# A change to a kernel

A Trainium2 kernel in raw Bass. Each change is traced through the code before it is run; then its result is given, and at the end why.

## The inputs

From the reference program:

~~~python
kernel_name = 'mk_macaron_d1_jaxref_r8_235b13'
~~~

The reference program's inputs, by name, type and shape:

~~~text
L0_attn_x: float32 [8, 512, 128]
L0_attn_Wq: float32 [128, 1024]
L0_attn_Wk: float32 [128, 1024]
L0_attn_Wv: float32 [128, 1024]
L0_attn_Wproj: float32 [1024, 128]
L0_attn_q_rms_w: float32 [64]
L0_attn_k_rms_w: float32 [64]
L0_attn_omega: float32 [16]
L0_attn_u: float32 [16, 64]
L0_ffn_W1: float32 [512, 128]
L0_ffn_b1: float32 [512]
L0_ffn_W2: float32 [128, 512]
L0_ffn_b2: float32 [128]
L0_ffn_scale: float32 []
~~~

## The kernel

This version passes the check below. Parts that the changes do not touch are left out, as marked.

~~~python
import math
from contextlib import ExitStack
import concourse.bass as bass
from concourse import mybir
ALU = mybir.AluOpType
ACT = mybir.ActivationFunctionType
AX = mybir.AxisListType
F32 = mybir.dt.float32
F16 = mybir.dt.float16
BF16 = mybir.dt.bfloat16
P = 128
LN_EPS = 1e-5
RMS_EPS = 1e-5
U_EPS = 1e-6
W_UP = 64.0
QKV_UP = 16.0
MASKED = -60000.0
EXP_SET = "natural_log_exp_and_others"
LAST, THIS, NEXT = -1, 0, 1
ORDER = {
    "tensor": {
        "lead": [
# ... lines 23 to 272 left out
UNITS = {"m": 2, "h": 4, "out": 1, "qk": 1, "gl": 1, "gr": 1, "t": 2, "a": 3, "nm": 1, "v": 1, "wp": 1, "yx": 1}
RING = (4, 5, 6, 7)
def units_of(s):
    if s[0] == "zt":
        return 2 if s[1] == "att" else 1
    return UNITS.get(s[0], 0)
def slopes_of(heads):
    start = 2.0 ** (-2.0 ** (-(math.log2(heads) - 3)))
    return [start * start ** i for i in range(heads)]
def macaron(nc: bass.Bass, x, Wq, Wk, Wv, Wproj, q_rms_w, k_rms_w, omega, u, W1, b1, W2, b2, scale, out):
    B, T, C = x.shape
    H, D = u.shape
    HD = H * D
    F = W1.shape[0]
    TB = T // P
    FB = F // P
    NP = H // 2
    HH = H // 2
    QH = H // 4
    RPT = P // FB
    LO_ROW = 32
    FIRST = 1
    GROW = 64
    MROW = 96
    assert C == P and T == 512 and F == 512 and D == 64 and H == 16 and B >= 3
    REGION = {0: (0, 512), 1: (512, 384), 3: (896, 128), 2: (1024, 256)}
    SCOLS = 1280
    SBANK = [((0,), 0, 512), ((1, 3), 512, 512), ((2,), 1024, 256)]
    with ExitStack() as ctx:
        def sb(name, shape, dt=F32):
            return ctx.enter_context(nc.sbuf_tensor(name, shape, dt))
        def sem(name):
            return ctx.enter_context(nc.semaphore(name))
        ps = ctx.enter_context(nc.psum_tensor("ps", [P, 8, 512], F32))
        Y_BANK = 3
        ident = sb("ident", [P, P])
        ident16 = sb("ident16", [P, P], F16)
        causal_row = sb("causal_row", [P, T], F16)
        causal_t16 = sb("causal_t16", [P, P], F16)
        rms_eps = sb("rms_eps", [P, 1])
        ln_eps = sb("ln_eps", [P, 1])
        half = sb("half", [P, H])
        jcol = sb("jcol", [P, TB])
        w1s = sb("w1s", [P, F])
        w2s = sb("w2s", [P, F])
        wqkv_h = sb("wqkv_h", [P, 3 * HD], F16)
        wqkv_l = sb("wqkv_l", [P, 3 * HD], F16)
        wp_h = sb("wp_h", [P, NP, C], F16)
        wp_l = sb("wp_l", [P, NP, C], F16)
        wu = sb("wu", [P, H])
        wu_h = sb("wu_h", [P, H], F16)
        wu_l = sb("wu_l", [P, H], F16)
        b1c = sb("b1c", [P, FB])
        b2ld = sb("b2ld", [LO_ROW + 1, C])
        b2cut = sb("b2cut", [LO_ROW + 1, C], F16)
        b2rows = sb("b2rows", [LO_ROW + 1, TB, C], F16)
        ones = sb("ones", [LO_ROW + 1, P], F16)
        sc = sb("sc", [P, 1])
        sc_up = sb("sc_up", [P, 1])
        qw = sb("qw", [P, 1])
        kw = sb("kw", [P, 1])
        qws = sb("qws", [P, 1])
        kws = sb("kws", [P, 1])
        om = sb("om", [P, H])
        om_e = sb("om_e", [P, H])
        om_n = sb("om_n", [P, H])
        slopes = sb("slopes", [P, H])
        u16 = sb("u16", [H, D])
        kw16 = sb("kw16", [H, D])
        usq = sb("usq", [H, D])
        un = sb("un", [H, 1])
        ones32 = sb("ones32", [H, P])
        x_in = sb("x_in", [P, TB, C])
        x_1 = sb("x_1", [P, TB, C])
        x_att = sb("x_att", [P, TB, C])
        x_2 = sb("x_2", [P, TB, C])
        x_out = sb("x_out", [P, TB, C])
        NORMS = ("a", "att", "c")
        stats = {n: sb(f"stats_{n}", [P, TB, 6]) for n in NORMS}
        mv = {n: sb(f"mv_{n}", [P, TB, 2]) for n in NORMS}
        lnv = {n: sb(f"lnv_{n}", [P, TB]) for n in NORMS}
        rstd = {n: sb(f"rstd_{n}", [P, TB]) for n in NORMS}
        shift = {n: sb(f"shift_{n}", [P, TB]) for n in NORMS}
        z = {n: sb(f"z_{n}", [P, TB, C]) for n in ("a", "att")}
        zt_h = {n: sb(f"zt_h_{n}", [P, T], F16) for n in ("a", "att")}
        zt_l = {n: sb(f"zt_l_{n}", [P, T], F16) for n in ("a", "att")}
        z["c"], zt_h["c"], zt_l["c"] = z["a"], zt_h["a"], zt_l["a"]
        ROWS = 32
        z_hl = sb("z_hl", [2 * ROWS, C], F16)
        sel = sb("sel", [2 * ROWS, 2 * FB, P], F16)
        od = sb("od", [P, 2 * FB])
        weff = sb("weff", [P, 2, F])
        w2_h = sb("w2_h", [P, F], F16)
        w_l = sb("w_l", [P, 2, F], F16)
        hid = sb("hid", [P, FB, T])
        hid_l = sb("hid_l", [P, FB, T], F16)
        sq = sb("sq", [P, 4, 512])
        ss = sb("ss", [P, 2, 2, TB, QH])
        ssl = sb("ssl", [P, 2, 2, TB, QH])
        rs = sb("rs", [P, 2, 2, TB, QH])
        qkn = sb("qkn", [P, 2, 4, 2, T // 2])
        UPPER, LOWER = (2, 1), (0, 3)
        v_buf = sb("v_buf", [P, 2 * TB * H * (D + 1)], F16)
        v_hl = v_buf[:, :].rearrange("p (a t h n) -> p a t h n", a=2, t=TB, h=H)
        qk1 = sb("qk1", [P, 4, 2, 2, 2, T], F16)
        qk2 = sb("qk2", [P, 4, 2, 2, 2, T], F16)
        lg = sb("lg", [P, TB, HH])
        lga = sb("lga", [P, TB, HH])
        lge = sb("lge", [P, TB, HH])
        lgl = sb("lgl", [P, TB, HH])
        lgp = sb("lgp", [P, TB, HH])
        softplus = sb("softplus", [P, TB, HH])
        gate = sb("gate", [P, TB, 2, HH])
        omr = sb("omr", [P, H])
        omj = sb("omj", [P, TB, 2, H])
        zero = sb("zero", [P, TB, 2, HH])
        gt = sb("gt", [P, TB, 4, HH], F16)
        gtt = sb("gtt", [4 * HH, T], F16)
        maxima = sb("maxima", [P, TB, H], F16)
        masked = sb("masked", [P, len(RING), T], F16)
        nmt = sb("nmt", [QH, T], F16)
        pt = sb("pt", [P, 2, SCOLS])
        pt_l = sb("pt_l", [P, 2, SCOLS], F16)
        rden = sb("rden", [P, TB])
        ytok = sb("ytok", [P, 2, TB, 2 * D])
        ytt = sb("ytt", [P, 2, 2, TB * P], F16)
        y_hl = sb("y_hl", [P, 2, 2, T], F16)
        qkn16 = qkn[:, :, :, :, :].bitcast(F16)
        flat = qk2[:, :, :, :, :, :].rearrange("p f n j i t -> p (f n j i t)").bitcast(F32)
        q2_flat, k2_flat = flat[:, 0:H * T // 2], flat[:, H * T // 2:H * T]
        w1_h = weff[:, 0, :].bitcast(BF16)[:, 1::2]
        hid_h = hid[:, :, :].bitcast(BF16)[:, :, 1::2]
        pt_h = pt[:, :, :].bitcast(BF16)[:, :, 1::2]
        wld = q2_flat[:, 0:3 * HD]
        wqk_ld = wld[:, 0:2 * HD].rearrange("p (q j n) -> p q j n", q=4, j=2)
        uk = q2_flat[:, 3 * HD:4 * HD]
        wpl = k2_flat[:, 0:NP * C].rearrange("p (a n) -> p a n", a=NP)
        def pair_of(p):
            return p // 4 * 4 + p % 2 * 2 + p // 2 % 2
        def head_of(h):
            return 2 * pair_of(h // 2) + h % 2
        def head(t, j, h):
            return t[:, h // QH, h % 2, j, h % QH // 2, :]
        def q1(h):
            return head(qk1, 1, h)
        def k1(h):
            return head(qk1, 0, h)
        def q2(h):
            return head(qk2, 0, h)
        def k2(h):
            return head(qk2, 1, h)
        def tokens(qd, t):
            return qkn[:, qd % 2, t // 2 * 2:t // 2 * 2 + 2, :, (t % 2) * P:(t % 2 + 1) * P]
        def of_heads(t):
            return t.rearrange("p (h d) -> p h d", d=D)
        def weight_pieces(w):
            return [w[:, i * HD:(i + 1) * HD] for i in range(3)]
# ... lines 430 to 473 left out
        s_mrow = sem("s_mrow")
        s_var = {n: sem(f"s_var_{n}") for n in NORMS}
        s_lnv = {n: sem(f"s_lnv_{n}") for n in NORMS}
        s_rstd = {n: sem(f"s_rstd_{n}") for n in NORMS}
        s_shift = {n: sem(f"s_shift_{n}") for n in NORMS}
        s_z = {n: sem(f"s_z_{n}") for n in NORMS}
        s_zt_h = {n: sem(f"s_zt_h_{n}") for n in NORMS}
        s_z_h = {n: sem(f"s_z_h_{n}") for n in ("a", "c")}
        s_z_l = {n: sem(f"s_z_l_{n}") for n in ("a", "c")}
# ... lines 483 to 509 left out
        s_y = sem("s_y")
        s_y_h = sem("s_y_h")
        s_y_l = sem("s_y_l")
        s_last_y_h = sem("s_last_y_h")
        s_y_turned = [sem(f"s_y_turned{i}") for i in range(2)]
        block = ctx.enter_context(nc.Block())
        def row_of(a):
            return a.rearrange("(o n) -> o n", o=1)
        parts = [("lead", -1), ("first", 0), *(("body", b) for b in range(1, B - 1)), ("final", B - 1), ("tail", B)]
        first_unit, units = {}, 0
        for name, b in parts:
            for s in ORDER["tensor"][name]:
                first_unit[(*s[:-1], b + s[-1])] = units
                units += units_of(s)
        class Part:
            def __init__(self, b):
                self.b = b
            def unit(self, stage, i=0):
                n = first_unit[(*stage[:-1], self.b + stage[-1])] + i
                return n % len(RING), n // len(RING)
            def bank(self, stage, i=0):
                return ps[:, RING[self.unit(stage, i)[0]], :]
            def room(self, eng, stage, i=0):
                r, uses = self.unit(stage, i)
                if uses > 0:
                    eng.wait_ge(work_taken[r], uses)
            def full(self, eng, stage, i=0):
                r, uses = self.unit(stage, i)
                eng.wait_ge(work_full[r], uses + 1)
            def taken(self, eng, stage, i=0, then=None):
                r, uses = self.unit(stage, i)
                if then is None or self.unit(then)[0] != r:
                    eng.wait_ge(work_taken[r], uses + 1)
            def filled_by(self, ins, stage, i=0):
                ins.then_inc(work_full[self.unit(stage, i)[0]], 1)
            def taken_by(self, ins, stage, i=0):
                ins.then_inc(work_taken[self.unit(stage, i)[0]], 1)
        def run(order, do):
            for name, b in parts:
                part = Part(b)
                for s in order[name]:
                    if s[0] in do:
                        do[s[0]](part, s, b + s[-1], *s[1:-1])
        def uses(b, qd):
            return (b * 4 + qd) // 2 + 1
        def place_upper(eng, qd, n):
            eng.dma_start(qk1[0:D, qd, n, :, :, :], qkn16[n * D:(n + 1) * D, qd % 2, 1:3, :, :]).then_inc(s_upper[qd % 2], 16)
        def place_lower(eng, qd, n):
            eng.dma_start(qk2[D:P, qd, n, :, :, :], qkn16[n * D:(n + 1) * D, qd % 2, 0:2, :, :]).then_inc(s_low[qd % 2], 16)
            eng.dma_start(qk2[0:D, qd, n, :, :, :], qkn16[n * D:(n + 1) * D, qd % 2, 2:4, :, :]).then_inc(s_low[qd % 2], 16)
        def shared(n, b):
            return (n, b) in (("a", 0), ("c", B - 1))
        def alone(n, b):
            return shared(n, b) or (n, b) == ("att", 0)
        def masked_by_dve(b, ib):
            return b > 0
        def attended(b):
            return x_in if b == B - 1 else x_2
        def shifts(n, b):
            return b + 1 if n == "c" else b
        shared_heads = (B - 1) * H
        def exponentials_low(eng, n, j):
            if n < shared_heads:
                eng.wait_ge(s_pt_l, n * 3 + j + 1)
            elif j == 1:
                eng.wait_ge(s_pt_l_dve, n - shared_heads + 1)
            else:
                eng.wait_ge(s_pt_l, shared_heads * 3 + (n - shared_heads) * 2 + (1 if j == 0 else 2))
        def pool_weights(n, b):
            return 2 * b - (1 if n == "a" and b > 0 else 0)
        @block.sync
        def _(sp):
            sp.dma_start(x_in[:, :, :], x[0].rearrange("(t p) c -> p t c", p=P)).then_inc(s_x, 16)
            sp.dma_start(w1ld, W1.rearrange("(a p) n -> p a n", p=P)).then_inc(s_wffn, 16)
            sp.dma_start(w2ld, W2).then_inc(s_wffn, 16)
            sp.dma_start(u16[:, :], u).then_inc(s_u, 16)
            sp.dma_start(kw16[:, :], row_of(k_rms_w).broadcast_to([H, D])).then_inc(s_u, 16)
            sp.dma_start(b1c[:, :], b1.rearrange("(a p) -> p a", p=P),
                         allow_slow_non_contiguous=True).then_inc(s_wffn, 16)
            for at in (0, LO_ROW):
                sp.dma_start(b2ld[at:at + 1, :], row_of(b2)).then_inc(s_wffn, 16)
            sp.dma_start(sc[:, :], row_of(scale).broadcast_to([P, 1])).then_inc(s_wffn, 16)
            sp.dma_start(om[:, :], row_of(omega).broadcast_to([P, H])).then_inc(s_wffn, 16)
            def load_weights(part, s, b):
                for f in range(2):
                    for j, w in enumerate((Wq, Wk)):
                        for q in range(2):
                            heads = w.rearrange("p (f i q n) -> p f q i n", f=2, i=2, q=2)[:, f, q, :, :]
                            sp.dma_start(wqk_ld[:, 2 * f + q, j, :].rearrange("p (i n) -> p i n", i=2), heads).then_inc(s_wqk[f], 16)
                sp.dma_start(wld[:, 2 * HD:3 * HD], Wv).then_inc(s_wvo, 16)
                sp.dma_start(wpl, Wproj.rearrange("(a p) n -> p a n", p=P)).then_inc(s_wvo, 16)
                for n in range(2):
                    sp.dma_start(qw[n * D:(n + 1) * D, :], q_rms_w.rearrange("(p o) -> p o", o=1)).then_inc(s_unit, 16)
                    sp.dma_start(kw[n * D:(n + 1) * D, :], k_rms_w.rearrange("(p o) -> p o", o=1)).then_inc(s_unit, 16)
            def constant_rows(part, s, b):
                sp.wait_ge(s_q1_zero, 4)
                sp.dma_start(qk1[D:P, :, :, 0, :, :], qk1[D:P, :, :, 1, :, :]).then_inc(s_k1_zero, 16)
                sp.wait_ge(s_k1_zero, 16)
                sp.wait_ge(s_rows16, 1)
                for at, j, rows in ((GROW, 1, slice(0, 4)), (MROW, 0, slice(4, 5))):
                    n = rows.stop - rows.start
                    sp.dma_start(qk1[at:at + n, :, :, j, :, :].rearrange("p q n i t -> p (q n) (i t)"),
                                 rows16[rows, :, :].rearrange("p i t -> p (i t)").unsqueeze(1).broadcast_to([n, 8, 2 * T])
                                 ).then_inc(s_rows, 16)
            def load_x(part, s, b, n):
                if n == "a" and b > 0:
                    sp.wait_ge(s_var["att"], b)
                    sp.dma_start(x_in[:, :, :], x[b].rearrange("(t p) c -> p t c", p=P)).then_inc(s_x, 16)
            def place_operands(part, s, b, qd):
                if b == 0 and qd == 0:
                    sp.wait_ge(s_wv_lo, 1)
                    sp.wait_ge(s_wp_lo, 1)
                both = range(1) if b == 0 and qd < 2 else range(2)
                sp.wait_ge(s_hi, b * H + (qd + 1) * QH)
                for n in both:
# ... lines 625 to 632 left out
            def turn_y(part, s, b, p):
                if p == 0 and b > 0:
                    part.full(sp, ("wp", 3, s[-1] - 1))
                if p >= 2 and p % 2 == 0:
                    part.full(sp, ("wp", p // 2 - 1, s[-1]))
                sp.wait_ge(s_y_l, b * NP + p + 1)
                sp.dma_start_transpose(y_hl[:, p % 2, :, :].rearrange("p a (t n) -> p (a t) n", n=P),
                                       ytt[:, p % 2, :, :].rearrange("p a n -> p (a n)")).then_inc(s_y_turned[p % 2], 16)
            def max_rows(part, s, b, qd):
                part.taken(sp, s)
                for n in range(2):
                    sp.dma_start(qk1[MROW:MROW + 1, qd, n, 1, :, :], nmt[n::2, :]).then_inc(s_mrow, 16)
            def store(part, s, b, n):
                if n == "c":
                    part.taken(sp, ("out", *s[1:]))
                    sp.dma_start(out[b].rearrange("(t p) c -> p t c", p=P), x_out[:, :, :]).then_inc(s_out, 16)
# ... lines 649 to 651 left out
        def _(pool):
# ... lines 653 to 657 left out
            g.iota(jcol[:, :], [[P, TB]], base=-(T // 2), channel_multiplier=1,
                   allow_small_or_imprecise_dtypes=True).then_inc(s_const, 1)
            g.iota(icol, [[-1, T]], base=T // 2, channel_multiplier=0,
                   allow_small_or_imprecise_dtypes=True).then_inc(s_icol, 1)
            for t, n in ((rms_eps, RMS_EPS), (ln_eps, LN_EPS), (half, 0.5)):
                g.memset(t[:, :], n).then_inc(s_const, 1)
            for h, s in enumerate(slopes_of(H)):
                last = g.memset(slopes[:, h:h + 1], s)
            last.then_inc(s_const, 1)
# ... lines 667 to 676 left out
            def clear_rows(part, s, b):
                pool.wait_ge(s_z["a"], TB)
                for qd in range(4):
                    g.memset(qk1[:, :, :, :, :, :].bitcast(F32)[:, qd, :, 1, :, :], 0.0).then_inc(s_q1_zero, 1)
            def length_of_u(part, s, b):
                pool.wait_ge(s_usq, 1)
                g.tensor_tensor(un[:, :], un[:, :], half[0:H, 0:1], ALU.pow).then_inc(s_unorm, 1)
            def diagonal_u(part, s, b):
                pool.wait_ge(s_u_unit, 1)
                pool.wait_ge(s_const, 13)
                g.tensor_tensor(udiag[:, :, :], usq[:, :].unsqueeze(1).broadcast_to([H, H, D]),
                                ident[0:H, 0:H].unsqueeze(2).broadcast_to([H, H, D]), ALU.mult).then_inc(s_udiag, 1)
            def exponentials_lo(part, s, b, h):
                n = b * H + h
                if n >= 2:
                    pool.wait_ge(s_pv, n - 1)
                for j, (_, col, width) in enumerate(SBANK):
                    if n >= shared_heads and j == 1:
                        continue
# ... lines 696 to 698 left out
            def y_lo(part, s, b, p):
                pool.wait_ge(s_y_h, b * NP + p + 1)
                g.tensor_tensor(ytt[:, p % 2, 1, :], ytok[:, p % 2, :, :].rearrange("p t n -> p (t n)"), ytt[:, p % 2, 0, :],
                                ALU.subtract).then_inc(s_y_l, 1)
            def weights_lo(part, s, b, n):
                part.taken(pool, s, 0)
                g.tensor_tensor(w_l[:, 0, :], weff[:, 0, :], w1_h, ALU.subtract).then_inc(s_w_l[n], 1)
                if not shared(n, b):
                    pool.wait_ge(s_w2_h[n], b + 1)
                    g.tensor_tensor(w_l[:, 1, :], weff[:, 1, :], w2_h[:, :], ALU.subtract).then_inc(s_w_l[n], 1)
            def hidden_lo(part, s, b, n):
                if shared(n, b):
                    return
                for r in range(FB):
                    part.taken(pool, s, r)
                    g.tensor_tensor(hid_l[:, r, :], hid[:, r, :], hid_h[:, r, :], ALU.subtract).then_inc(s_hid_l[n], 1)
            def over_rms(part, s, b, qd, th):
                pool.wait_ge(s_rs, (b * 4 + qd) * 2 + th + 1)
                for t in (2 * th, 2 * th + 1):
                    qk = tokens(qd, t).rearrange("p j i (h n) -> p j i h n", n=D)
                    r = rs[:, :, qd % 2, t, :].rearrange("p j (i h) -> p j i h", h=2)
                    g.tensor_tensor(qk, qk, r.unsqueeze(4).broadcast_to([P, 2, 2, 2, D]), ALU.mult).then_inc(s_qkn, 1)
# ... lines 721 to 734 left out
            def value_weights_lo(part, s, b):
                pool.wait_ge(s_z["att"], TB)
                pool.wait_ge(s_w_up, 1)
                g.tensor_tensor(weight_pieces(wqkv_l)[2], weight_pieces(wld)[2], weight_pieces(wqkv_h)[2],
                                ALU.subtract).then_inc(s_wv_lo, 1)
            def out_weights_lo(part, s, b):
                pool.wait_ge(s_wp_up, 1)
                g.tensor_tensor(wp_l[:, :, :], wpl, wp_h[:, :, :], ALU.subtract).then_inc(s_wp_lo, 1)
# ... lines 743 to 745 left out
        def _(act):
# ... lines 747 to 749 left out
            def select_rows(part, s, b):
                for at in (0, ROWS):
                    first = at + FIRST
                    even = ident[at:at + ROWS, first:first + 4 * FB].rearrange("p (r two) -> p r two", two=2)[:, :, 0:1]
                    a.activation(sel[at:at + ROWS, :, :], even.broadcast_to([ROWS, 2 * FB, P]), ACT.Copy).then_inc(s_sel, 1)
            def setup(part, s, b):
                act.wait_ge(s_omn, 1)
                a.activation(om_e[:, :], om_n[:, :], ACT.Exp).then_inc(s_oml, 1)
                act.wait_ge(s_oml, 1)
                a.activation(om_n[:, :], om_e[:, :], ACT.Ln, bias=1.0).then_inc(s_oml, 1)
            def qkv_weights(part, s, b, i):
                act.wait_ge(*((s_wqk[i], 64) if i < 2 else (s_wvo, 32)))
                a.activation(weight_pieces(wqkv_h)[i], weight_pieces(wld)[i], ACT.Copy, scale=QKV_UP).then_inc(s_w_hi, 1)
                if i == 2:
                    a.activation(weight_pieces(wld)[i], weight_pieces(wld)[i], ACT.Copy, scale=QKV_UP).then_inc(s_w_up, 1)
            def out_weights(part, s, b):
                act.wait_ge(s_wvo, 32)
                a.activation(wp_h[:, :, :], wpl, ACT.Copy, scale=W_UP).then_inc(s_wp_hi, 1)
                a.activation(wpl, wpl, ACT.Copy, scale=W_UP).then_inc(s_wp_up, 1)
            def zt_hi(part, s, b, n):
                width = T // units_of(s)
                for i in range(units_of(s)):
                    part.full(act, s, i)
                    if shared(n, b):
                        act.wait_ge(s_od[n], b + 1)
                    a.activation(zt_h[n][:, i * width:(i + 1) * width], part.bank(s, i)[:, 0:width],
                                 ACT.Copy).then_inc(s_zt_h[n], 1)
            def w2_hi(part, s, b, n):
                part.taken(act, s, 1)
                a.activation(w2_h[:, :], weff[:, 1, :], ACT.Copy).then_inc(s_w2_h[n], 1)
            def gelu_table(part, s, b, n):
                act.preload_act_table_set("gelu_and_others")
            def gelu(part, s, b, n):
                for r in range(FB):
                    part.full(act, s, r)
                    part.taken_by(a.activation(hid[:, r, :], part.bank(s, r), ACT.Gelu, bias=b1c[:, r:r + 1],
                                               scale=1.0 / W_UP), s, r)
                if (n, b) != ("c", B - 1):
                    act.preload_act_table_set(EXP_SET)
            def take_qk(part, s, b, qd, t):
                if t == 0 and b * 4 + qd >= 2:
                    act.wait_ge(s_upper[qd % 2], (uses(b, qd) - 1) * 32)
                    act.wait_ge(s_low[qd % 2], (uses(b, qd) - 1) * 64)
                blk = (b * 4 + qd) * TB + t
                part.full(act, s)
                if blk >= 4:
                    act.wait_ge(s_sqsum, blk - 3)
                a.activation(sq[:, blk % 4, :], part.bank(s), ACT.Square).then_inc(s_sq, 1)
                part.taken_by(a.activation(tokens(qd, t), part.bank(s).rearrange("p (j i n) -> p j i n", j=2, i=2), ACT.Copy), s)
            def inverse_rms(part, s, b, qd, th):
                n = (b * 4 + qd) * 2 + th + 1
                def two(t):
                    return t[:, :, qd % 2, 2 * th:2 * th + 2, :].rearrange("p j t m -> p j (t m)")
                act.wait_ge(s_sqsum, n * 2)
                a.activation(two(ssl), two(ss), ACT.Ln, bias=rms_eps[:, :],
                             scale=1.0 / (D * QKV_UP * QKV_UP)).then_inc(s_ssl, 1)
                act.wait_ge(s_ssl, n)
                a.activation(two(rs), two(ssl), ACT.Exp, scale=-0.5).then_inc(s_rs, 1)
            def inverse_root(part, s, b, n):
                act.wait_ge(s_var[n], b + 1)
                a.activation(lnv[n][:, :], mv[n][:, :, 1], ACT.Ln, bias=ln_eps[:, :]).then_inc(s_lnv[n], 1)
                act.wait_ge(s_lnv[n], b + 1)
                a.activation(rstd[n][:, :], lnv[n][:, :], ACT.Exp, scale=-0.5).then_inc(s_rstd[n], 1)
            def normalize(part, s, b, n):
                if alone(n, b):
                    return
                src = {"a": x_in, "att": x_1, "c": attended(b)}[n]
                act.wait_ge(s_shift[n], shifts(n, b))
                for t in range(TB):
                    a.activation(z[n][:, t, :], src[:, t, :], ACT.Identity, bias=shift[n][:, t:t + 1],
                                 scale=rstd[n][:, t:t + 1]).then_inc(s_z[n], 1)
                    if t == 0 and n != "att":
                        a.activation(z_hl[0:ROWS, :], src[0:ROWS, 0, :], ACT.Identity, bias=shift[n][0:ROWS, 0:1],
                                     scale=rstd[n][0:ROWS, 0:1]).then_inc(s_z_h[n], 1)
            def gate_softplus(part, s, b, hf):
                part.taken(act, ("gl", *s[1:]))
                a.activation(lga[:, :, :], lg[:, :, :], ACT.Abs, scale=1.0 / W_UP).then_inc(s_lga, 1)
                act.wait_ge(s_lga, b * 2 + hf + 1)
                a.activation(lge[:, :, :], lga[:, :, :], ACT.Exp, scale=-1.0).then_inc(s_lge, 1)
                a.activation(lgp[:, :, :], lg[:, :, :], ACT.Relu, scale=1.0 / W_UP).then_inc(s_lgp, 1)
                act.wait_ge(s_lge, b * 2 + hf + 1)
                a.activation(lgl[:, :, :], lge[:, :, :], ACT.Ln, bias=1.0).then_inc(s_lgl, 1)
            def hi_parts(part, s, b, p):
                if b == 0 and p == 0:
                    act.wait_ge(s_prepared, 1)
                for j, w in enumerate((qws, kws)):
                    part.full(act, s, j)
                    a.activation(qkn16[:, p // 2 % 2, UPPER[j], p % 2, :], part.bank(s, j), ACT.Identity, scale=w[:, :]).then_inc(s_hi, 1)
            def place_odd_heads(part, s, b, qd):
                if b == 0 and qd < 2:
                    if qd == 0:
                        act.wait_ge(s_k1_zero, 16)
                        act.wait_ge(s_wv_lo, 1)
                        act.wait_ge(s_wp_lo, 1)
                    act.wait_ge(s_hi, (qd + 1) * QH)
                    place_upper(act, qd, 1)
                    part.taken(act, ("t", 2 * qd + 1, s[-1]), 1)
                    place_lower(act, qd, 1)
            def v_hi(part, s, b, j, t):
                part.full(act, s)
                a.activation(v_hl[:, 0, t, j * HH:(j + 1) * HH, 0:D], part.bank(s).rearrange("p (h n) -> p h n", n=D),
                             ACT.Copy).then_inc(s_v_h, 1)
            def exponentials(part, s, b, h):
                n = b * H + h
                if n >= 2:
                    act.wait_ge(s_pv, n - 1)
                for j, (_, col, width) in enumerate(SBANK):
                    if n >= 2:
                        exponentials_low(act, n - 2, j)
                    act.wait_ge(s_s_ps, n * 3 + j + 1)
                    c = slice(col, col + width)
                    a.activation(pt[:, h % 2, c], ps[:, j, 0:width], ACT.Exp).then_inc(s_exp, 1)
            def take_max_rows(part, s, b, qd):
                part.full(act, s)
                g = b * 4 + qd
                if g > 0:
                    act.wait_ge(s_mrow, g * 32)
                part.taken_by(a.activation(nmt[:, :], part.bank(s)[0:QH, :].bitcast(F16)[:, 0:T], ACT.Copy, scale=-1.0), s)
            def y_hi(part, s, b, p):
                n = b * NP + p
                act.wait_ge(s_y, 2 * n + 2)
                if n >= 2:
                    act.wait_ge(s_y_turned[p % 2], n // 2 * 16)
                a.activation(ytt[:, p % 2, 0, :], ytok[:, p % 2, :, :].rearrange("p t n -> p (t n)"), ACT.Copy).then_inc(s_y_h, 1)
            def last_y_hi(part, s, b):
                part.full(act, ("wp", NP // 2 - 2, s[-1]))
                part.full(act, s)
                a.activation(y_hl[:, 1, 0, :], part.bank(s), ACT.Copy).then_inc(s_last_y_h, 1)
# ... lines 878 to 881 left out
        def _(pe):
            pe.wait_ge(s_const, 13)
            def setup(part, s, b):
                pe.wait_ge(s_wffn, 16 * 7)
                for r in range(FB):
                    pe.transpose(ps[:, 0, r * P:(r + 1) * P], w1ld[:, r, :], ident[:, :]).then_inc(s_w12_ps, 1)
                for r in range(FB):
                    pe.transpose(ps[:, 1, r * P:(r + 1) * P], w2ld[:, r * P:(r + 1) * P], ident[:, :]).then_inc(s_w12_ps, 1)
            def product(dst, ah, al, bh, bl, first=True, last=True):
                pe.matmul(dst, ah, bh, start=first, stop=False)
                pe.matmul(dst, ah, bl, start=False, stop=False)
                return pe.matmul(dst, al, bh, start=False, stop=last)
            def turn(part, s, src):
                part.room(pe, s)
                for t in range(TB):
                    mm = pe.transpose(part.bank(s)[:, t * P:(t + 1) * P], src(t), ident[:, :])
                part.filled_by(mm, s)
            def zt(part, s, b, n):
                blocks = TB // units_of(s)
                for i in range(units_of(s)):
                    part.room(pe, s, i)
                    for t in range(blocks):
                        pe.wait_ge(s_z[n], b * TB + blocks * i + t + 1)
                        mm = pe.transpose(part.bank(s, i)[:, t * P:(t + 1) * P], z[n][:, blocks * i + t, :], ident[:, :])
                    part.filled_by(mm, s, i)
            def spread_even_tokens(part, s, b, n):
# ... lines 908 to 910 left out
                for i in range(2):
                    part.room(pe, s, i)
                    for r in range(FB):
                        mm = pe.matmul(part.bank(s, i)[:, r * C:(r + 1) * C], sel[:, i * FB + r, :], z_hl[:, :],
                                       start=True, stop=True)
                    part.filled_by(mm, s, i)
            def hidden(part, s, b, n):
                pe.wait_ge(s_w_l[n], pool_weights(n, b) + 1)
                part.taken(pe, ("zt", *s[1:]), 0, then=s)
                for r in range(FB):
                    c = slice(r * P, (r + 1) * P)
                    part.room(pe, s, r)
                    part.filled_by(product(part.bank(s, r), w1_h[:, c], w_l[:, 0, c], zt_h[n][:, :], zt_l[n][:, :]), s, r)
            def ffn_out(part, s, b, n):
                if shared(n, b):
                    pe.wait_ge(s_w_l_dve, 1 if n == "a" else 2)
                else:
                    pe.wait_ge(s_w_l[n], pool_weights(n, b) + 2)
                if b == 0 and n == "a":
                    pe.wait_ge(s_b2, 1)
                part.room(pe, s)
                pe.matmul(part.bank(s), ones[:, :], b2rows[:, :, :].rearrange("p t c -> p (t c)"), start=True, stop=False)
                for r in range(FB):
                    if shared(n, b):
                        pe.wait_ge(s_hid_l_dve, r + 1 + (0 if n == "a" else FB))
                    else:
                        pe.wait_ge(s_hid_l[n], (shifts(n, b) - 1) * FB + r + 1)
                    w = slice(r * P, (r + 1) * P)
# ... lines 939 to 952 left out
            def project_v(part, s, b, j, t):
                if b == 0 and t == 0:
                    pe.wait_ge(s_wv_lo, 1)
                w = slice(2 * HD + j * 512, 2 * HD + j * 512 + 512)
                c = slice(t * P, (t + 1) * P)
                part.room(pe, s)
                part.filled_by(product(part.bank(s), zt_h["att"][:, c], zt_l["att"][:, c], wqkv_h[:, w], wqkv_l[:, w]), s)
# ... lines 960 to 969 left out
            def gate_rows(part, s, b, hf):
                pe.wait_ge(s_gt, b * 2 + hf + 1)
                part.room(pe, s)
                for t in range(TB):
                    mm = pe.transpose(part.bank(s)[0:4 * HH, :].bitcast(F16)[:, t * P:(t + 1) * P],
                                      gt[:, t, :, :].rearrange("p r h -> p (r h)"), ident16[:, :])
                part.filled_by(mm, s)
            def turn_heads(part, s, b, p):
                pe.wait_ge(s_qkn, (b * 4 + p // 2 + 1) * TB)
                for j in range(2):
                    part.room(pe, s, j)
                    for t in range(TB):
                        mm = pe.transpose(part.bank(s, j)[:, t * P:(t + 1) * P],
                                          tokens(p // 2, t)[:, j, p % 2, :], ident[:, :])
                    part.filled_by(mm, s, j)
            def max_scores(part, s, b, h):
# ... lines 986 to 989 left out
                pe.wait_ge(s_gates[qd % 2], uses(b, qd) * 32)
                for i, blocks in enumerate(((3,), (2, 0), (1,))):
                    part.room(pe, s, i)
                    for ib in blocks:
                        keys = (ib + 1) * P
                        col = 384 if len(blocks) == 2 and ib == 0 else 0
                        dst = part.bank(s, i)[:, col:col + keys]
                        by_dve = masked_by_dve(b, ib)
                        mm = pe.matmul(dst, q1(h)[0:MROW, ib * P:keys], k1(h)[0:MROW, 0:keys], start=True, stop=by_dve)
                        if not by_dve:
                            mm = pe.matmul(dst[:, ib * P:keys], ident16[:, :], causal_row[:, T - P:T], start=False, stop=True)
                    part.filled_by(mm, s, i)
            def turn_max(part, s, b, qd):
                part.taken(pe, ("a", qd * QH + QH - 1, s[-1]), 2, then=s)
                part.room(pe, s)
                for t in range(TB):
                    mm = pe.transpose(part.bank(s)[0:QH, :].bitcast(F16)[:, t * P:(t + 1) * P],
                                      maxima[:, t, qd * QH:(qd + 1) * QH], ident16[:, :])
                part.filled_by(mm, s)
            def scores(part, s, b, h):
                n = b * H + h
                if h % QH == 0:
                    pe.wait_ge(s_mrow, (b * 4 + h // QH + 1) * 32)
                    pe.wait_ge(s_low[h // QH % 2], uses(b, h // QH) * 64)
                for j, (blocks, first, _) in enumerate(SBANK):
                    if n > 0:
                        pe.wait_ge(s_exp, (n - 1) * 3 + j + 1)
                    for kb in blocks:
                        col, width = REGION[kb]
                        dst = ps[:, j, col - first:col - first + width]
                        keys = slice(kb * P, kb * P + P)
                        pe.matmul(dst, k1(h)[:, keys], q1(h)[:, kb * P:T], start=True, stop=False)
                        pe.matmul(dst, k2(h)[:, keys], q2(h)[:, kb * P:T], start=False, stop=False)
                        mm = pe.matmul(dst[:, 0:P], ident16[:, :], causal_t16[:, :], start=False, stop=True)
                    mm.then_inc(s_s_ps, 1)
            def weighted(part, s, b, h):
                n = b * H + h
                pe.wait_ge(s_exp, (n + 1) * 3)
                for j in ((2,) if n < shared_heads else (1, 2)):
                    exponentials_low(pe, n, j)
                if n == 0:
                    for t in range(TB):
                        part.taken(pe, ("v", 0, t, s[-1]))
                else:
                    pe.wait_ge(s_y, n)
                for ib in range(TB):
                    dst = ps[:, Y_BANK, ib * (D + 1):(ib + 1) * (D + 1)]
                    for kb in range(ib + 1):
                        col = REGION[kb][0] + (ib - kb) * P
# ... lines 1039 to 1042 left out
            def turn_last_y(part, s, b):
                pe.wait_ge(s_y, 2 * NP * B)
                part.room(pe, s)
                for t in range(TB):
                    mm = pe.transpose(part.bank(s)[:, t * P:(t + 1) * P], ytok[:, 1, t, :], ident[:, :])
                part.filled_by(mm, s)
            def spread_u(part, s, b):
                pe.wait_ge(s_setup, 1)
                pe.wait_ge(s_udiag, 1)
                for f in range(2):
                    mm = pe.matmul(ps[:, f, :], ones32[:, :], udiag[:, :, :].rearrange("p h d -> p (h d)")[:, f * 512:(f + 1) * 512],
                                   start=True, stop=True)
                mm.then_inc(s_ub, 1)
            def keep_clock(part, s, b, at, n):
                if at > 1:
                    pe.wait_ge(s_exp, H * B * 3)
                for _ in range(n):
                    pe.matmul(ps[:, 2, :], ident16[:, :], causal_t16[:, :].unsqueeze(1).broadcast_to([P, TB, P]), start=True, stop=True)
            def project_out(part, s, b, i):
                last = b == B - 1 and i == NP // 2 - 1
                pe.wait_ge(s_y_turned[0], (b * NP // 2 + i + 1) * 16)
                if last:
                    part.taken(pe, ("yx", s[-1]))
                else:
                    pe.wait_ge(s_y_turned[1], (b * NP // 2 + i + 1) * 16)
                if b == 0:
# ... lines 1069 to 1080 left out
        def _(dve):
            d = nc.vector
            steps = {"n": 0}
            def link(ins):
                steps["n"] += 1
                ins.then_inc(dve_step, 1)
                dve.wait_ge(dve_step, steps["n"])
            d.memset(v_hl[:, 0, :, :, D:D + 1], 1.0)
# ... lines 1089 to 1095 left out
            def setup(part, s, b):
                dve.wait_ge(s_wffn, 16 * 7)
                dve.wait_ge(s_rows16, 1)
                link(d.tensor_scalar(om_e[:, :], om[:, :], -1.0, None, ALU.mult))
                d.tensor_tensor(om_n[:, :], om[:, :], om_e[:, :], ALU.min).then_inc(s_omn, 1)
                d.tensor_scalar(sc_up[:, :], sc[:, :], W_UP, None, ALU.mult)
                dve.wait_ge(s_w12_ps, 2 * FB)
                d.tensor_scalar(w1s[:, :], ps[:, 0, :], W_UP, None, ALU.mult)
                d.tensor_scalar(w2s[:, :], ps[:, 1, :], W_UP, None, ALU.mult).then_inc(s_setup, 1)
            def bias_rows(part, s, b):
                dve.wait_ge(s_wffn, 16 * 7)
                top, low = slice(0, 1), slice(LO_ROW, LO_ROW + 1)
                d.tensor_scalar(b2rows[top, :, :], b2ld[top, :].unsqueeze(1).broadcast_to([1, TB, C]), W_UP, None, ALU.mult)
                link(d.tensor_scalar(b2cut[low, :], b2ld[low, :], W_UP, None, ALU.mult))
                d.scalar_tensor_tensor(b2rows[low, :, :], b2ld[low, :].unsqueeze(1).broadcast_to([1, TB, C]), W_UP,
                                       b2cut[low, :].unsqueeze(1).broadcast_to([1, TB, C]), ALU.mult, ALU.subtract).then_inc(s_b2, 1)
            def qkv_weights(part, s, b, i):
                dve.wait_ge(s_w_hi, i + 1)
                d.scalar_tensor_tensor(weight_pieces(wqkv_l)[i], weight_pieces(wld)[i], QKV_UP, weight_pieces(wqkv_h)[i],
                                       ALU.mult, ALU.subtract).then_inc(s_w_lo, 1)
            def gate_factors():
                dve.wait_ge(s_oml, 2)
                for hf in range(2):
                    r = slice(hf * HH, (hf + 1) * HH)
                    ins = d.scalar_tensor_tensor(omr[:, r], om[:, r], 0.0,
                                                 om_n[:, r], ALU.max, ALU.add)
                link(ins)
                dve.wait_ge(s_const, 13)
                link(d.tensor_tensor(omr[:, :], omr[:, :], slopes[:, :], ALU.mult))
                d.tensor_copy(omj[:, :, 0, :], omr[:, :].unsqueeze(1).broadcast_to([P, TB, H]))
                d.tensor_tensor(omj[:, :, 1, :], omr[:, :].unsqueeze(1).broadcast_to([P, TB, H]),
                                jcol[:, :].unsqueeze(2).broadcast_to([P, TB, H]), ALU.mult)
            def squares_of_u(part, s, b):
                dve.wait_ge(s_u, 32)
                link(d.tensor_tensor(usq[:, :], u16[:, :], u16[:, :], ALU.mult))
                d.tensor_reduce(un[:, :], usq[:, :], AX.X, ALU.add).then_inc(s_usq, 1)
            def unit_u(part, s, b):
                dve.wait_ge(s_unorm, 1)
                d.tensor_tensor(usq[:, :], u16[:, :], kw16[:, :], ALU.mult)
                link(d.tensor_scalar(un[:, :], un[:, :], U_EPS, None, ALU.max))
                link(d.reciprocal(un[:, :], un[:, :]))
                d.scalar_tensor_tensor(usq[:, :], usq[:, :], W_UP / math.sqrt(D), un[:, :].broadcast_to([H, D]), ALU.mult,
                                       ALU.mult).then_inc(s_u_unit, 1)
            def gate_weights(part, s, b):
                dve.wait_ge(s_unit, 64)
                d.tensor_scalar(qws[:, :], qw[:, :], 1.0 / (math.sqrt(D) * QKV_UP), None, ALU.mult)
                d.tensor_scalar(kws[:, :], kw[:, :], 1.0 / QKV_UP, None, ALU.mult)
                dve.wait_ge(s_ub, 1)
                for f in range(2):
                    dve.wait_ge(s_wqk[f], 64)
                    def pairs(t):
                        return t.rearrange("p (i q n) -> p q i n", i=2, q=2)
                    ins = d.tensor_tensor(pairs(uk[:, f * 512:(f + 1) * 512]),
                                          wqk_ld[:, 2 * f:2 * f + 2, 1, :].rearrange("p q (i n) -> p q i n", i=2),
                                          pairs(ps[:, f, :]), ALU.mult)
                link(ins)
                for hf in range(2):
                    ins = d.tensor_reduce(wu[:, hf * HH:(hf + 1) * HH], of_heads(uk[:, hf * 512:(hf + 1) * 512]), AX.X, ALU.add)
                link(ins)
                link(d.tensor_copy(wu_h[:, :], wu[:, :]))
                d.tensor_tensor(wu_l[:, :], wu[:, :], wu_h[:, :], ALU.subtract).then_inc(s_prepared, 1)
                dve.wait_ge(s_prepared, 1)
            def statistics(part, s, b, n):
                src = {"a": x_in, "att": x_1, "c": attended(b)}[n]
                if n == "a":
                    dve.wait_ge(s_x, (b + 1) * 16)
                for t in range(TB):
                    ins = d.bn_stats(stats[n][:, t, :], src[:, t, :])
                link(ins)
                for t in range(TB):
                    ins = d.bn_aggr(mv[n][:, t, :], stats[n][:, t, :])
                ins.then_inc(s_var[n], 1)
            def mean_shift(part, s, b, n):
                dve.wait_ge(s_rstd[n], b + 1)
                if alone(n, b):
                    src = {"a": x_in, "att": x_1, "c": attended(b)}[n]
                    for t in range(TB):
                        d.tensor_scalar(z[n][:, t, :], src[:, t, :], mv[n][:, t, 0:1], rstd[n][:, t:t + 1], ALU.subtract,
                                        ALU.mult).then_inc(s_z[n], 1)
                        if t == 0 and n != "att":
                            d.tensor_scalar(z_hl[0:ROWS, :], src[0:ROWS, 0, :], mv[n][0:ROWS, 0, 0:1], rstd[n][0:ROWS, 0:1],
                                            ALU.subtract, ALU.mult).then_inc(s_z_h[n], 1)
                    return
                d.scalar_tensor_tensor(shift[n][:, :], mv[n][:, :, 0], -1.0, rstd[n][:, :], ALU.mult,
                                       ALU.mult).then_inc(s_shift[n], 1)
            def first_rows_lo(part, s, b, n):
                dve.wait_ge(s_z[n], b * TB + 1)
                dve.wait_ge(s_z_h[n], b + 1)
                d.tensor_tensor(z_hl[ROWS:2 * ROWS, :], z[n][0:ROWS, 0, :], z_hl[0:ROWS, :], ALU.subtract).then_inc(s_z_l[n], 1)
            def first_rows(part, s, b):
                first_rows_lo(part, s, b, "a")
            def zt_lo(part, s, b, n):
                width = T // units_of(s)
                if (n, b) == ("a", 0):
                    dve.wait_ge(s_setup, 1)
                if n != "att" and (n, b) != ("a", 0):
                    first_rows_lo(part, s, b, n)
                for i in range(units_of(s)):
                    c = slice(i * width, (i + 1) * width)
                    part.full(dve, s, i)
                    if not shared(n, b):
                        dve.wait_ge(s_zt_h[n], b * units_of(s) + i + 1)
                    if n != "att":
                        odd = part.bank(s, i)[:, FIRST + 1:FIRST + 1 + 4 * FB].rearrange("p (r two) -> p r two", two=2)[:, :, 0]
                        d.tensor_scalar(od[:, :], odd, sc_up[:, :], None, ALU.mult).then_inc(s_od[n], 1)
                    if shared(n, b):
                        return
                    part.taken_by(d.tensor_tensor(zt_l[n][:, c], part.bank(s, i)[:, 0:width], zt_h[n][:, c], ALU.subtract), s, i)
            def adapted_weights(part, s, b, n):
                dve.wait_ge(s_od[n], b + 1)
                part.full(dve, s, 0)
                for r in range(FB):
                    c = slice(r * C, (r + 1) * C)
                    ins = d.scalar_tensor_tensor(weff[:, 0, c], part.bank(s, 0)[:, c], od[:, r:r + 1], w1s[:, c], ALU.mult,
                                                 ALU.add)
                part.taken_by(ins, s, 0)
                if shared(n, b):
                    turned = ("zt", *s[1:])
                    dve.wait_ge(s_zt_h[n], b + 1)
                    part.taken_by(d.tensor_tensor(zt_l[n][:, :], part.bank(turned), zt_h[n][:, :], ALU.subtract), turned)
                part.full(dve, s, 1)
                for r in range(FB):
                    def part_of(w):
                        return w.rearrange("p (k r q) -> p k r q", k=FB, r=FB)[:, :, r, :]
                    even = part.bank(s, 1)[:, r * C:(r + 1) * C].rearrange("p (q k) -> p k q", k=FB)
                    ins = d.scalar_tensor_tensor(part_of(weff[:, 1, :]), even, od[:, FB + r:FB + r + 1], part_of(w2s[:, :]),
                                                 ALU.mult, ALU.add)
                part.taken_by(ins, s, 1)
                if (n, b) == ("a", 0):
                    gate_factors()
                if shared(n, b):
                    dve.wait_ge(s_w2_h[n], b + 1)
                    d.tensor_tensor(w_l[:, 1, :], weff[:, 1, :], w2_h[:, :], ALU.subtract).then_inc(s_w_l_dve, 1)
            def hidden_lo(part, s, b, n):
                if shared(n, b):
                    for r in range(FB):
                        part.taken(dve, s, r)
                        d.tensor_tensor(hid_l[:, r, :], hid[:, r, :], hid_h[:, r, :], ALU.subtract).then_inc(s_hid_l_dve, 1)
            def exponentials_lo(part, s, b, h):
                if b == B - 1:
                    n = b * H + h
                    dve.wait_ge(s_pv, n - 1)
                    dve.wait_ge(s_exp, n * 3 + 2)
                    _, col, width = SBANK[1]
                    c = slice(col, col + width)
                    d.tensor_tensor(pt_l[:, h % 2, c], pt[:, h % 2, c], pt_h[:, h % 2, c], ALU.subtract).then_inc(s_pt_l_dve, 1)
# ... lines 1242 to 1250 left out
            def add_attention(part, s, b, i):
                src, dst = x_1 if i == 0 else x_att, attended(b) if i == NP // 2 - 1 else x_att
                part.full(dve, s)
                part.taken_by(d.scalar_tensor_tensor(dst[:, :, :].rearrange("p t c -> p (t c)"), part.bank(s),
                                                     1.0 / (W_UP * QKV_UP), src[:, :, :].rearrange("p t c -> p (t c)"),
                                                     ALU.mult, ALU.add), s)
                part.taken(dve, s)
            def square_sums(part, s, b, qd, t):
                blk = (b * 4 + qd) * TB + t
                dve.wait_ge(s_sq, blk + 1)
                d.tensor_reduce(ss[:, :, qd % 2, t, :], sq[:, blk % 4, :].rearrange("p (j m d) -> p j m d", j=2, d=D), AX.X,
                                ALU.add).then_inc(s_sqsum, 1)
            def take_logits(part, s, b, hf):
                part.full(dve, s)
                dve.wait_ge(s_rs, (b * 2 + hf + 1) * 4)
                part.taken_by(d.tensor_tensor(lg[:, :, :].rearrange("p t (i q n) -> p (t i) q n", q=2, n=2),
                                              part.bank(s)[:, 0:TB * HH].rearrange("p (t q n) -> p t q n", q=2, n=2),
                                              rs[:, 1, :, :, :].rearrange("p q t (i n) -> p (t i) q n", n=2), ALU.mult), s)
            def take_gate_rows(part, s, b, hf):
                part.full(dve, s)
                g = b * 2 + hf
                if g > 0:
                    for i in range(2):
                        dve.wait_ge(s_gates[i], g * 32)
                part.taken_by(d.tensor_copy(gtt[:, :], part.bank(s)[0:4 * HH, :].bitcast(F16)[:, 0:T]), s)
            def lo_parts(part, s, b, p):
                for j, w in enumerate((qws, kws)):
                    part.full(dve, s, j)
                    dve.wait_ge(s_hi, b * H + p * 2 + j + 1)
                    part.taken_by(d.scalar_tensor_tensor(qkn16[:, p // 2 % 2, LOWER[j], p % 2, :], part.bank(s, j), w[:, :],
                                                         qkn16[:, p // 2 % 2, UPPER[j], p % 2, :], ALU.mult, ALU.subtract), s, j)
            def row_maxima(part, s, b, h):
                for i, blocks in enumerate(((3,), (2, 0), (1,))):
                    part.full(dve, s, i)
                    for ib in blocks:
                        col = 384 if len(blocks) == 2 and ib == 0 else 0
                        top = maxima[:, ib, h:h + 1]
                        if masked_by_dve(b, ib):
                            ins = d.tensor_tensor_reduce(masked[:, part.unit(s, i)[0], col:col + (ib + 1) * P],
                                                         part.bank(s, i)[:, col:col + (ib + 1) * P], causal_row[:, T - (ib + 1) * P:T],
                                                         1.0, -3.0e38, ALU.add, ALU.max, top)
                        else:
                            ins = d.tensor_reduce(top, part.bank(s, i)[:, col:col + (ib + 1) * P], AX.X, ALU.max)
                    part.taken_by(ins, s, i)
            def over_sums(part, s, b, h):
                n = b * H + h
                y = ps[:, Y_BANK, 0:TB * (D + 1)].rearrange("p (t n) -> p t n", n=D + 1)
                dve.wait_ge(s_pv, n + 1)
                d.reciprocal(rden[:, :], y[:, :, D]).then_inc(s_rden, 1)
# ... lines 1300 to 1304 left out
            def v_lo(part, s, b, j, t):
                part.full(dve, s)
                dve.wait_ge(s_v_h, (b * 2 + j) * TB + t + 1)
                hs = slice(j * HH, (j + 1) * HH)
                part.taken_by(d.tensor_tensor(v_hl[:, 1, t, hs, 0:D], part.bank(s).rearrange("p (h n) -> p h n", n=D),
                                              v_hl[:, 0, t, hs, 0:D], ALU.subtract), s)
            def last_y_lo(part, s, b):
                part.full(dve, s)
                dve.wait_ge(s_last_y_h, 1)
                part.taken_by(d.tensor_tensor(y_hl[:, 1, 1, :], part.bank(s), y_hl[:, 1, 0, :], ALU.subtract), s)
# ... lines 1315 to 1319 left out
_INS = ["L0_attn_x", "L0_attn_Wq", "L0_attn_Wk", "L0_attn_Wv", "L0_attn_Wproj", "L0_attn_q_rms_w", "L0_attn_k_rms_w",
        "L0_attn_omega", "L0_attn_u", "L0_ffn_W1", "L0_ffn_b1", "L0_ffn_W2", "L0_ffn_b2", "L0_ffn_scale"]
def kernel(**inputs):
# ... lines 1323 to 1327 left out
    for name in _INS:
# ... lines 1329 to 1331 left out
        args.append(nc.dram_tensor(f"in_{name}", a.shape, mybir.dt.from_np(a.dtype), kind="ExternalInput").ap())
    shape = arrays["in_L0_attn_x"].shape
    args.append(nc.dram_tensor("out_0", shape, F32, kind="ExternalOutput").ap())
# ... lines 1335 to 1338 left out
~~~

## The check

Each version is built for the chip and then run in the instruction-level simulator with its race detector on. The run must end, and the outputs must be finite and agree with the reference within bounds. A version can fail by a data race, a semaphore race, a deadlock, NaN or inf, wrong values, a read of memory that it has not written, or a refusal by the build. The simulator fills memory that was never written with NaN and refuses most reads of bytes that still belong to an earlier tile.

## Change 1, to the kernel above

~~~diff
--- before.py
+++ after.py
@@ -350,6 +350,8 @@
         NORMS = ("a", "att", "c")
         stats = {n: sb(f"stats_{n}", [P, TB, 6]) for n in NORMS}
         mv = {n: sb(f"mv_{n}", [P, TB, 2]) for n in NORMS}
+        mv_ps = {n: ps[:, Y_BANK, 384 + 2 * TB * i:384 + 2 * TB * (i + 1)].rearrange("p (t n) -> p t n", n=2)
+                 for i, n in enumerate(NORMS)}
         lnv = {n: sb(f"lnv_{n}", [P, TB]) for n in NORMS}
         rstd = {n: sb(f"rstd_{n}", [P, TB]) for n in NORMS}
         shift = {n: sb(f"shift_{n}", [P, TB]) for n in NORMS}
@@ -561,6 +563,8 @@
             return (n, b) in (("a", 0), ("c", B - 1))
         def alone(n, b):
             return shared(n, b) or (n, b) == ("att", 0)
+        def moments(n, b):
+            return mv[n] if alone(n, b) else mv_ps[n]
         def masked_by_dve(b, ib):
             return b > 0
         def attended(b):
@@ -807,7 +811,7 @@
                 a.activation(two(rs), two(ssl), ACT.Exp, scale=-0.5).then_inc(s_rs, 1)
             def inverse_root(part, s, b, n):
                 act.wait_ge(s_var[n], b + 1)
-                a.activation(lnv[n][:, :], mv[n][:, :, 1], ACT.Ln, bias=ln_eps[:, :]).then_inc(s_lnv[n], 1)
+                a.activation(lnv[n][:, :], moments(n, b)[:, :, 1], ACT.Ln, bias=ln_eps[:, :]).then_inc(s_lnv[n], 1)
                 act.wait_ge(s_lnv[n], b + 1)
                 a.activation(rstd[n][:, :], lnv[n][:, :], ACT.Exp, scale=-0.5).then_inc(s_rstd[n], 1)
             def normalize(part, s, b, n):
@@ -1163,7 +1167,7 @@
                     ins = d.bn_stats(stats[n][:, t, :], src[:, t, :])
                 link(ins)
                 for t in range(TB):
-                    ins = d.bn_aggr(mv[n][:, t, :], stats[n][:, t, :])
+                    ins = d.bn_aggr(moments(n, b)[:, t, :], stats[n][:, t, :])
                 ins.then_inc(s_var[n], 1)
             def mean_shift(part, s, b, n):
                 dve.wait_ge(s_rstd[n], b + 1)
@@ -1176,7 +1180,7 @@
                             d.tensor_scalar(z_hl[0:ROWS, :], src[0:ROWS, 0, :], mv[n][0:ROWS, 0, 0:1], rstd[n][0:ROWS, 0:1],
                                             ALU.subtract, ALU.mult).then_inc(s_z_h[n], 1)
                     return
-                d.scalar_tensor_tensor(shift[n][:, :], mv[n][:, :, 0], -1.0, rstd[n][:, :], ALU.mult,
+                d.scalar_tensor_tensor(shift[n][:, :], moments(n, b)[:, :, 0], -1.0, rstd[n][:, :], ALU.mult,
                                        ALU.mult).then_inc(s_shift[n], 1)
             def first_rows_lo(part, s, b, n):
                 dve.wait_ge(s_z[n], b * TB + 1)
~~~

### Trace

1. The diff, hunk by hunk.
 - Hunk 1 adds `mv_ps`: views of `ps[:, Y_BANK, ...]`, bank 3, columns 384..391 ("a"), 392..399 ("att"), 400..407 ("c"), fp32, each [P, 4, 2].
 - Hunk 2 adds `moments(n, b)`: `mv[n]` when `alone`, otherwise `mv_ps[n]`.
 - Hunk 3: the ScalarE `Ln` in `inverse_root` reads `moments(n, b)[:, :, 1]`.
 - Hunk 4: VectorE `bn_aggr` writes `moments(n, b)[:, t, :]`.
 - Hunk 5: the shift computation in `mean_shift` reads `moments(n, b)[:, :, 0]`.
 No semaphore changes.

2. Bounds and names. `ps` is entered before `sb("mv_...")`, and `Y_BANK = 3` stands right after it, so both exist when the dict is built. Columns 384..407 lie within 512. The attention output takes `TB * (D + 1)` = 4 × 65 = 260 columns, 0..259. The bytes are therefore disjoint, and `RING = (4, 5, 6, 7)` keeps work units out of bank 3, with scores in banks 0..2. No byte overlap arises.

3. Operand legality. `bn_aggr` writes fp32 to PSUM, a 4-byte dtype, which VectorE may write. The shift instruction has one PSUM tensor input, `moments`, and one SBUF input, `rstd`. ScalarE may read PSUM. The rearrange of 8 columns to (4, 2) is exact.

4. Same names on write and read. For b = 0: "a" and "att" are alone, so they use `mv`. "c" at b = 0 uses `mv_ps["c"]` with B ≥ 3. For b = B-1, "c" is alone. The branch in `mean_shift` that uses `mv[n]` runs only under `alone(n, b)`, and the other uses `moments`. The same (n, b) reaches all three places, so no unwritten read follows.

5. Accumulate bits: can a matmul in bank 3 spoil columns 384..407? The Trainium skill's PSUM page states that `first_mm` clears bits, not data, across the bank, and engine writes do not touch the bits. No matmul writes those columns, so the values survive.

6. Bank sharing in time. The same page says two engines on one bank × quadrant at once raise `PSUM_COLLISION`, even at disjoint columns, reads included, and that guarding must be by bank. Before the change, bank 3 had TensorE writes in `weighted` and VectorE reads in `over_sums`, ordered by `s_pv` and `s_y`. Do the new accesses get such ordering?

7. New VectorE write against TensorE. `weighted` for head n waits `s_exp >= (n + 1) * 3`, the low parts, and `s_y >= n`, which says that `over_sums` of head n-1 is done but nothing of VectorE's later work. It then writes bank 3 until `s_pv` reaches n+1. Apart from VectorE's own `dve_step`, `statistics` waits only on `s_x` for "a", or on nothing visible, then runs `bn_aggr`. Example: "a" at b = 1 waits `s_x >= 32`, whose load waits `s_var["att"] >= 1`; that is before batch 0's heads end. Placement in the ORDER lists is left out, so whether VectorE reaches it between `over_sums` of one head and the next is not visible. Yet after `over_sums` of head n-1 increments `s_y`, TensorE is free to start `weighted` of n, while VectorE proceeds to its next stages. Any `statistics` placed among the heads lands in that interval, with no wait on `s_pv`.

8. Could it sit where no head is in flight? For "att" at b ≥ 1, `x_1` of batch b is made by `add_ffn` and the normalized tokens feed `project_qk` of batch b. The pipeline parts `first`, `body`, `final` with LAST/THIS/NEXT offsets indicate next-batch norms overlap current heads; that `load_x` for b waits only on `s_var["att"] >= b` points the same way. For "c" at b, `x_2` follows `project_out` of the last pair of batch b, which needs all its heads; the next batch's heads can then be running.

9. New ScalarE read against TensorE. `inverse_root` waits `s_var[n] >= b + 1`, which orders it after `bn_aggr` but not after a `weighted` that is still open. It reads bank 3 while `weighted` may write columns 0..259 there, and also beside VectorE's `over_sums` reads. ScalarE runs ahead to `exponentials` of later heads, gated by `s_pv >= n - 1`, which leaves `weighted` of n-1 open at the time. Nothing holds TensorE back for this read, and `weighted` has no wait on `s_lnv`.

10. Shift read: VectorE after `s_rstd`, with the same exposure to TensorE as step 7.

11. The left-out lines of `weighted` and `over_sums` hold the matmul and `s_pv`/`s_y` increments; ORDER is also left out, so exact neighbours cannot be named. The diff adds no wait in any of them.

12. Weighing. Values, legality and bytes hold up. The one fault is bank 3 touched by ScalarE and VectorE with no order against TensorE's writes, met whenever a norm overlaps the heads, which the batch pipelining makes likely. The forecast is a PSUM bank conflict reported as a data race; the remaining chance of passing is that the hidden order separates them.

Verdict before the run: it fails with a data race (chance of passing: 15 in 100).

### Result

The version failed with a data race.

~~~text
PsumBankConflict: PSUM bank conflict (core 0): PE WRITE(ps) and the earlier DVE WRITE(ps) both use PSUM bank 3, partitions 0-31, and nothing orders them: the earlier instruction is DVE instruction #161 and engine PE is only synchronized with DVE instructions through #152.
Prior Instruction I-17839 : DVE BNStatsAggregate out=[dt.float32@ps_set+1926:[[4096, 128], [1, 2]]] in=[dt.float32@stats_a_set+18:[[24, 128], [1, 6]]]  update:S[s_var_a]++1
Current Instruction I-6200 :  PE Matmult wait:S[s_y]>=1 out=[dt.float32@ps_set+1536:[[4096, 128], [1, 65]]] in=[dt.float16@v_buf_set+65:[[8320, 128], [1, 65]], dt.bfloat16@pt_set+2561:[[5120, 128], [2, 128]]] start_tensor_calc=True stop_tensor_calc=False tile_size=(128, 128) tile_position=(0, 0) 
~~~

## Why change 1 failed

Another version passed the same check. Against the failing version:

~~~diff
--- before.py
+++ after.py
@@ -350,10 +350,8 @@
         NORMS = ("a", "att", "c")
         stats = {n: sb(f"stats_{n}", [P, TB, 6]) for n in NORMS}
         mv = {n: sb(f"mv_{n}", [P, TB, 2]) for n in NORMS}
-        mv_ps = {n: ps[:, Y_BANK, 384 + 2 * TB * i:384 + 2 * TB * (i + 1)].rearrange("p (t n) -> p t n", n=2)
-                 for i, n in enumerate(NORMS)}
         lnv = {n: sb(f"lnv_{n}", [P, TB]) for n in NORMS}
-        rstd = {n: sb(f"rstd_{n}", [P, TB]) for n in NORMS}
+        rstd = {n: mv[n][:, :, 1] for n in NORMS}
         shift = {n: sb(f"shift_{n}", [P, TB]) for n in NORMS}
         z = {n: sb(f"z_{n}", [P, TB, C]) for n in ("a", "att")}
         zt_h = {n: sb(f"zt_h_{n}", [P, T], F16) for n in ("a", "att")}
@@ -563,8 +561,6 @@
             return (n, b) in (("a", 0), ("c", B - 1))
         def alone(n, b):
             return shared(n, b) or (n, b) == ("att", 0)
-        def moments(n, b):
-            return mv[n] if alone(n, b) else mv_ps[n]
         def masked_by_dve(b, ib):
             return b > 0
         def attended(b):
@@ -811,9 +807,9 @@
                 a.activation(two(rs), two(ssl), ACT.Exp, scale=-0.5).then_inc(s_rs, 1)
             def inverse_root(part, s, b, n):
                 act.wait_ge(s_var[n], b + 1)
-                a.activation(lnv[n][:, :], moments(n, b)[:, :, 1], ACT.Ln, bias=ln_eps[:, :]).then_inc(s_lnv[n], 1)
+                a.activation(lnv[n][:, :], mv[n][:, :, 1], ACT.Ln, bias=ln_eps[:, :]).then_inc(s_lnv[n], 1)
                 act.wait_ge(s_lnv[n], b + 1)
-                a.activation(rstd[n][:, :], lnv[n][:, :], ACT.Exp, scale=-0.5).then_inc(s_rstd[n], 1)
+                a.activation(rstd[n], lnv[n][:, :], ACT.Exp, scale=-0.5).then_inc(s_rstd[n], 1)
             def normalize(part, s, b, n):
                 if alone(n, b):
                     return
@@ -1167,7 +1163,7 @@
                     ins = d.bn_stats(stats[n][:, t, :], src[:, t, :])
                 link(ins)
                 for t in range(TB):
-                    ins = d.bn_aggr(moments(n, b)[:, t, :], stats[n][:, t, :])
+                    ins = d.bn_aggr(mv[n][:, t, :], stats[n][:, t, :])
                 ins.then_inc(s_var[n], 1)
             def mean_shift(part, s, b, n):
                 dve.wait_ge(s_rstd[n], b + 1)
@@ -1180,8 +1176,7 @@
                             d.tensor_scalar(z_hl[0:ROWS, :], src[0:ROWS, 0, :], mv[n][0:ROWS, 0, 0:1], rstd[n][0:ROWS, 0:1],
                                             ALU.subtract, ALU.mult).then_inc(s_z_h[n], 1)
                     return
-                d.scalar_tensor_tensor(shift[n][:, :], moments(n, b)[:, :, 0], -1.0, rstd[n][:, :], ALU.mult,
-                                       ALU.mult).then_inc(s_shift[n], 1)
+                d.tensor_reduce(shift[n][:, :], mv[n][:, :, :], AX.X, ALU.mult, negate=True).then_inc(s_shift[n], 1)
             def first_rows_lo(part, s, b, n):
                 dve.wait_ge(s_z[n], b * TB + 1)
                 dve.wait_ge(s_z_h[n], b + 1)
~~~

The rule comes from the skill's PSUM page and the checker enforces it: two engines must not touch one bank × quadrant at once, even at disjoint columns. `mv_ps` put moments in `Y_BANK`, bank 3, which `weighted` writes.

The message's DVE write starts at 1926 = 3 × 512 + 390. That is column 384 + 6, so it is t = 3 of "a", in a later batch than 0, because `moments("a", 0)` is `mv`. The PE matmul starts at 1536, column 0, 65 wide. It waits `s_y >= 1`, and its operand offset 2561 = 2 × 1280 + 1 selects `pt` half 1, so it is head 1 of batch 0.

Of VectorE's work, this `weighted` itself waits only for `over_sums` of the previous head, and PE is synchronized with DVE only through #152. `bn_aggr` is #161 and increments only `s_var_a`, which no printed PE line waits on. Nothing orders the pair.

The repair drops `mv_ps` and `moments`, sends `bn_aggr` to SBUF `mv`, and makes `Ln` and the shift read `mv`. No statistic touches bank 3 any more, which cures the fault. The `rstd` alias has no part in that.

A chip would be harmed if the two overlapped in time. The skill page measures `PSUM_COLLISION` for TensorE write against VectorE write, with the VectorE write mostly dropped. Not run on a chip.

The trace in hindsight. The forecast was right. Step 7 decided it: of VectorE's work before the last batch, `weighted` waits for `n > 0` only on `s_y >= n`, and `statistics` has no wait on `s_pv`. The message confirms that with n = 1 and "a".

Step 9 is false in "Nothing holds TensorE back for this read": `weighted` waits `s_exp >= (n + 1) * 3`, which ScalarE raises in its own order, so a head whose `exponentials` follow `inverse_root` is held behind the read. A head whose `exponentials` came before the read and whose `weighted` is still open is not.

Steps 7 and 8 inferred the placement of the norms among the heads from left-out ORDER lists. The result settles it for "a" in a batch after 0. It does not show the ScalarE read or the shift read colliding. The passing version has neither access in PSUM.

To carry over. When a small buffer moves into free columns of a PSUM bank that a matmul also writes, check for a wait in both directions between the engines by bank and quadrant, since disjoint columns do not separate them.
